# A change to a kernel

A Trainium2 kernel in raw Bass. Each change is traced through the code before it is run; then its result is given, and at the end why.

## The inputs

From the reference program:

~~~python
kernel_name = 'mk_adj_preln_d1_adj_r2_b0ef6a'
_drawn_inputs = setup_inputs
def setup_inputs(seed: int=0):
    np.random.seed(seed)
    _w = jnp.asarray
    def _rec_inputs():
        import jax
        import jax.numpy as jnp
        _gk = jax.random.key(seed)
        x = 7.22e-05 + 1 * jax.random.normal(jax.random.fold_in(_gk, 1), (8, 1024, 512), jnp.float32)
        _a = jax.random.bernoulli(jax.random.fold_in(_gk, 2), 0.0078125, (8, 1024, 1024))
        _a = jnp.logical_or(_a, jnp.swapaxes(_a, -1, -2))
        _a = jnp.logical_or(_a, jnp.eye(1024, dtype=bool))
        _af = _a.astype(jnp.float32)
        _af = _af * jax.random.uniform(jax.random.fold_in(_gk, 3), (8, 1024, 1024), jnp.float32, 0.05, 4.42607)
        adj = _af
        return (x, adj)
    x, adj = _rec_inputs()
    def _L0_gnn_setup():
        import jax, jax.numpy as jnp
        import numpy as np
        NUM_HEADS = 16
        key = jax.random.key(seed)
        ks = jax.random.split(key, 7)
        B, N, D = (16, 256, 512)
        return {'x': jax.random.normal(ks[0], (B, N, D), dtype=jnp.float32), 'spatial_encoding': jax.random.normal(ks[1], (B, N, N), dtype=jnp.float32), 'edge_encoding': jax.random.normal(ks[2], (B, N, N), dtype=jnp.float32), 'Wq': jax.random.normal(ks[3], (D, D), dtype=jnp.float32) * D ** (-0.5), 'Wk': jax.random.normal(ks[4], (D, D), dtype=jnp.float32) * D ** (-0.5), 'Wv': jax.random.normal(ks[5], (D, D), dtype=jnp.float32) * D ** (-0.5), 'Wo': jax.random.normal(ks[6], (D, D), dtype=jnp.float32) * D ** (-0.5)}
    _L0_gnn_all = _L0_gnn_setup()
    _L0_gnn_in = {k: v for k, v in _L0_gnn_all.items() if k in ('Wq', 'Wk', 'Wv', 'Wo')}
    del _L0_gnn_all
    return {'x': x, 'adj': adj, 'L0_gnn_Wq': _L0_gnn_in['Wq'], 'L0_gnn_Wk': _L0_gnn_in['Wk'], 'L0_gnn_Wv': _L0_gnn_in['Wv'], 'L0_gnn_Wo': _L0_gnn_in['Wo']}
def setup_inputs(seed=0):
    import zlib
    import numpy as np
    out = dict(_drawn_inputs(seed))
    spreads = {}
    factors = {'L0_gnn_Wq': 3.005, 'L0_gnn_Wk': 2.957}
    for name, (base, spread) in spreads.items():
        noise = np.random.default_rng([zlib.crc32(name.encode()), seed]).standard_normal(out[name].shape)
        drawn = base * np.exp(spread * noise) if base else spread * noise
        out[name] = jnp.asarray(drawn.astype(out[name].dtype))
    for name, factor in factors.items():
        out[name] = (out[name] * factor).astype(out[name].dtype)
    return out
~~~

## The kernel

This version passes the check below. Parts that the changes do not touch are left out, as marked.

~~~python
from contextlib import ExitStack
import concourse.bass as bass
from concourse import mybir
F32 = mybir.dt.float32
F32R = mybir.dt.float32r
ALU = mybir.AluOpType
ACT = mybir.ActivationFunctionType
P = 128
B, N, D = 8, 1024, 512
H = 16
HD = D // H
J = P // HD
G = H // J
T = N // P
KC = D // P
SLOTS = T * 8
BSLOTS = G * SLOTS
STEPS = G * T * J
EPS = 1e-5
SCALE = D ** -0.5
BIG = 3.0e38
T_LAG = 10
PV_LAG = 12
DVE_BLOCKS = (0, 3, 6)
TAIL = PV_LAG + 5
def plan():
    def four(s):
        return s, s + 1, s + 2, s + 3
    def two(s):
        return s, s, s + 1, s + 1
    parts = []
# ... lines 32 to 48 left out
        for unit, slots in sorted(where.items(), key=lambda kv: kv[1][0]):
# ... lines 50 to 52 left out
PLAN = plan()
def exists(g, unit, first, last):
    if first and g == 0 and (unit[0] == "o" or unit in (("rT", 1), ("rB", 1))):
        return False
    if first and g == 0 and unit == ("q", 1):
        return False
    return not (last and g == G - 1 and (unit == ("q", 0) or unit[0] in ("hT", "k", "vT", "v")))
def ranks(first, last):
    order = [(g, u) for _, g, u, p, _ in PLAN if p == 0 and exists(g, u, first, last)]
    return {x: n for n, x in enumerate(order)}
RANK = {(f, la): ranks(f, la) for f in (False, True) for la in (False, True)}
NORM_AT = [tuple(2 * SLOTS + 17 + 8 * t + n for n in (0, 1, 3)) for t in range(4)] + [
    tuple((G - 1) * SLOTS + 13 + 2 * (t - 4) + n for n in (0, 1, 4)) for t in range(4, T)]
INVERT_STEPS = 5
UNITS = len(RANK[False, False])
FIRST_UNITS = len(RANK[True, False])
HEAD = ([("hT", t) for t in range(4)] + [("k", 0)] + [("hT", t) for t in range(4, T)]
        + [("k", 1), ("q", 0), ("q", 1), ("vT", 0), ("v", 0), ("vT", 1), ("v", 1)])
SPLIT_AT = {0: "k", HEAD.index(("k", 0)): "q", HEAD.index(("q", 1)): "v"}
HEAD_UNITS = len(HEAD)
W_ORDER = "kvq"
FIRST_ORDER = "kqv"
SPLIT = ("hT", "k", "q")
HEAD_SPLITS = sum(u[0] in SPLIT for u in HEAD)
SPLITS = [x for x in RANK[False, False] if x[1][0] in SPLIT]
LACK = UNITS - FIRST_UNITS
def fed(b, g, unit):
    if unit == ("q", 1):
        return b, g
    return (b, g + 1) if g + 1 < G else (b + 1, 0)
def adj_gnn(nc, x, adj, wq, wk, wv, wo, ident_in, pick_in, out):
    with ExitStack() as ctx:
        def sb(name, shape, dt=F32):
            return ctx.enter_context(nc.sbuf_tensor(name, shape, dt))
        def psum(name, shape):
            return ctx.enter_context(nc.psum_tensor(name, shape, F32))
        def sem(name):
            return ctx.enter_context(nc.semaphore(name))
        ident = sb("ident", [P, P])
        pick = sb("pick", [32, 4, P], F32R)
        half = sb("half", [P, 1])
        w_part = sb("w_part", [P, 2, 2, KC, P], F32R)
        wo_sb = sb("wo_sb", [P, KC, D])
        xbuf = sb("xbuf", [P, 4, D])
# ... lines 97 to 100 left out
        hT_hi = sb("hT_hi", [P, KC, N], F32R)
# ... lines 102 to 106 left out
        v_sb = sb("v_sb", [P, 2, T, P])
# ... lines 108 to 113 left out
        rinv_parts = sb("rinv_parts", [P, 32], F32R)
        rT = sb("rT", [32, P], F32R)
        oT = sb("oT", [P, G, N])
        scores = psum("scores", [P, 2, N])
        blockT = psum("blockT", [P, 2, J * P])
        o_acc = psum("o_acc", [P, D])
        side = psum("side", [P, D])
        w_split = {n: nc.dram_tensor(f"w{n}_split", (P, 2, KC, D), F32, kind="Internal").ap() for n in "qkv"}
        def chunks(room):
            return room.rearrange("p a (c o) -> p (a c) o", o=D)
# ... lines 124 to 129 left out
        part = part_hi[:, :], part_lo[:, :]
        first_part = {("k", 0): part, ("q", 1): part,
                      ("q", 0): tuple(probs[:, 1, 0, c * D:(c + 1) * D].bitcast(F32R) for c in range(2)),
                      ("k", 1): tuple(probs[:, 1, 1, c * D:(c + 1) * D].bitcast(F32R) for c in range(2))}
# ... lines 134 to 136 left out
        w_lo_set = sem("w_lo_set")
# ... lines 138 to 151 left out
        side_computed = sem("side_computed")
        hi_split = sem("hi_split")
        side_retired = sem("side_retired")
# ... lines 155 to 168 left out
        def wait(eng, s, value):
            if not isinstance(value, int) or value > 0:
                eng.wait_ge(s, value)
        def wait_apart(eng, s, value):
            wait(eng, s, value)
            if not isinstance(value, int):
                eng.sem_inc(passed, 1)
        def unit_index(b, first, last, g, unit):
            r = RANK[first, last][g, unit]
            if first:
                return HEAD_UNITS + r
            return b * UNITS + (HEAD_UNITS - LACK) + r
        def split_index(b, g, unit):
            return HEAD_SPLITS - 1 + b * len(SPLITS) + SPLITS.index((g, unit))
        def w_slot(g, n):
            return (g * 3 + W_ORDER.index(n) - 3) % 2
        def w_count(b, g, n):
            return (b * (G * 3 // 2) + (g * 3 + W_ORDER.index(n) - 3) // 2 + 1) * 16
        def end_index(n):
            return (B - 1) * UNITS + (HEAD_UNITS - LACK) + len(RANK[False, True]) + n
        def brought(eng, i_tile, mi):
            if mi in DVE_BLOCKS:
                wait(eng, dve_brought, i_tile * len(DVE_BLOCKS) + DVE_BLOCKS.index(mi) + 1)
            else:
                acts = [m for m in range(8) if m not in DVE_BLOCKS]
                wait(eng, act_brought, i_tile * len(acts) + acts.index(mi) + 1)
        def bodies(eng, body, tail):
            body(0, True, False)
            with eng.Fori(1, B - 1) as b:
                body(b, False, False)
            body(B - 1, False, True)
            tail()
        def units_ending(kap, first, last):
            return [(g, u) for s, g, u, _, end in PLAN if s == kap and end and exists(g, u, first, last)]
        @block.sync
        def _(sp):
            def load_x(b, t, after_norm):
                if after_norm:
                    if t >= 4:
                        wait_apart(sp, y_stored[t % 4], (b * 2 + 1) * 16)
                sp.dma_start(xbuf[:, t % 4, :], x[b, t * P:(t + 1) * P, :]).then_inc(x_loaded[t % 4], 16)
            def load_w(g, n):
                slot = w_slot(g, n)
                sp.dma_start(w_part[:, slot].bitcast(F32), w_split[n][:, :, :, g * P:(g + 1) * P]).then_inc(w_loaded[slot], 16)
            def stack_k(buf, c, index, parts=part):
                hi, lo = parts
                wait_apart(sp, side_retired, index + 1)
                for j in range(J):
                    for quad, rows in enumerate((hi, lo, hi, lo)):
                        sp.dma_start(k_stack[quad * HD:(quad + 1) * HD, buf, j, c * D:(c + 1) * D].bitcast(F32),
                                     rows[j * HD:(j + 1) * HD, :].bitcast(F32)).then_inc(k_stacked[c][j], 16)
            def stack_q(c, index, used, parts=part):
                hi, lo = parts
                wait_apart(sp, side_retired, index + 1)
                wait_apart(sp, qk_done, used)
                for j in range(J):
                    for quad, rows in enumerate((hi, hi, lo, lo)):
                        sp.dma_start(q_stack[quad * HD:(quad + 1) * HD, j, c * D:(c + 1) * D].bitcast(F32),
                                     rows[j * HD:(j + 1) * HD, :].bitcast(F32)).then_inc(q_stacked[c][j], 16)
            def keep_w(n):
                i = FIRST_ORDER.index(n)
                for half_of, done in enumerate((w_hi_set, w_lo_set)):
                    wait(sp, done, i + 1)
                    sp.dma_start(w_split[n][:, half_of], w_first[n][half_of].bitcast(F32)).then_inc(w_kept[n], 16)
            def store_y(b, t, index):
                wait_apart(sp, side_retired, index + 1)
                sp.dma_start(out[b, t * P:(t + 1) * P, :], xbuf[:, t % 4, :]).then_inc(y_stored[t % 4], 16)
            sp.dma_start(ident[:, :], ident_in).then_inc(const_loaded, 16)
            for t in range(4):
                load_x(0, t, False)
# ... lines 239 to 242 left out
            for t in range(4, T):
                wait(sp, side_computed, HEAD.index(("hT", t - 4)) + 1)
                load_x(0, t, False)
            stack_k(0, 0, HEAD.index(("k", 0)))
# ... lines 247 to 250 left out
            stack_k(0, 1, HEAD.index(("k", 1)), first_part["k", 1])
            wait(sp, side_computed, HEAD.index(("q", 1)) + 1)
            wait(sp, w_kept["q"], 32)
            stack_q(0, HEAD.index(("q", 0)), 0, first_part["q", 0])
# ... lines 255 to 257 left out
            keep_w("v")
            sp.dma_start(wo_sb[:, :, :], wo.rearrange("(c p) o -> p c o", p=P)).then_inc(wo_loaded, 16)
            wait(sp, w_kept["v"], 32)
            load_w(1, "v")
            wait(sp, side_computed, HEAD.index(("vT", 1)) + 1)
            def body(b, first, last):
                for kap in range(BSLOTS):
                    g, lam = kap // SLOTS, kap % SLOTS
                    for gu, u in units_ending(kap - 1, first, last):
                        index = unit_index(b, first, last, gu, u)
                        bf, gf = fed(b, gu, u)
                        if u in (("k", 1), ("q", 1), ("vT", 1)):
                            nb, ng, nn = bf, gf, {"k": "q", "vT": "k", "q": "v"}[u[0]]
                            if u[0] != "k":
                                nb, ng = (bf, gf + 1) if gf + 1 < G else (bf + 1, 0)
                            if not (last and (ng == 0)):
                                wait_apart(sp, side_computed, index + 1)
                                load_w(ng, nn)
                        if u[0] == "k":
                            stack_k((gu + 1) % 2, u[1], index)
                        if u[0] == "q":
                            stack_q(u[1], index, b * STEPS + gu * T * J + (T * J // 2 if u[1] == 0 else 0))
                        if u[0] == "o":
                            store_y(b - 1, u[1], index)
                            if u[1] < 4:
                                load_x(b - 1, u[1] + 4, True)
                        if u[0] == "hT" and u[1] < 4:
                            wait_apart(sp, side_computed, index + 1)
                            load_x(b + 1, u[1] + 4, False)
                    if g == G - 1 and not last and lam % 8 == 7:
                        t = lam // 8
                        wait_apart(sp, max_done, b * STEPS + (g * T + t) * J + J)
                        sp.dma_start(adj_sb[:, t, :], adj[b + 1, t * P:(t + 1) * P, :]).then_inc(adj_loaded[t], 16)
                    if g == 1 and lam in (10, 12, 14, 16) and not last:
                        t = (lam - 10) // 2
                        if not first:
                            wait_apart(sp, y_stored[t], b * 2 * 16)
                        load_x(b + 1, t, False)
                    if g == G - 1 and lam in (52, 54, 56, 58):
                        t = (lam - 52) // 2
                        if last:
                            wait_apart(sp, y_stored[t], b * 2 * 16)
                        else:
                            wait_apart(sp, side_computed, unit_index(b, first, last, g, ("hT", t + 4)) + 1)
                        load_x(b, t, True)
            def tail():
                for t in range(T):
                    store_y(B - 1, t, end_index(2 + t))
                    if t < 4:
                        load_x(B - 1, t + 4, True)
                for i in range(4):
                    wait_apart(sp, y_stored[i], B * 2 * 16)
            bodies(sp, body, tail)
        @block.tensor
        def _(pe):
            def side_part(b, g, unit, p, end, index, head=False):
                kind, c = unit
                if p == 0:
                    wait(pe, side_retired, index)
                if kind == "hT":
                    wait(pe, normed, b * T + c + 1)
                    for i in range(KC):
                        last = nc.tensor.transpose(side[:, i * P:(i + 1) * P],
                                                   xbuf[:, c % 4, i * P:(i + 1) * P], ident[:, :])
                elif kind in ("k", "q", "vT"):
                    n = kind[0]
                    slot = w_slot(g, n)
                    if head:
                        if p == 0:
                            wait(pe, w_hi_set, FIRST_ORDER.index(n) + 1)
                            wait(pe, w_lo_set, FIRST_ORDER.index(n) + 1)
                        weights = [w_first[n][w][:, p, 0:P] for w in range(2)]
                    else:
                        if p == 0 and unit != ("q", 1):
                            wait(pe, w_loaded[slot], w_count(b, g, n))
                        weights = [w_part[:, slot, w, p, :] for w in range(2)]
                    for i, (w, h) in enumerate(((0, hT_hi), (0, hT_lo), (1, hT_hi))):
                        last = nc.tensor.matmul(side[:, :], weights[w], h[:, p, c * D:(c + 1) * D],
                                                start=p == 0 and i == 0, stop=p == KC - 1 and i == 2)
                elif kind == "v":
                    for i in range(4):
                        last = nc.tensor.transpose(side[:, i * P:(i + 1) * P], v_sb[:, g % 2, c * 4 + i, :],
                                                   ident[:, :])
                elif kind == "rT":
                    wait(pe, r_ready, b * G * 2 + g * 2 + c + 1)
                    last = nc.tensor.transpose(side[0:32, 0:P], rinv_parts[:, :].bitcast(F32), ident[:, :])
                elif kind == "rB":
                    for i in range(4):
                        last = nc.tensor.matmul(side[:, i * P:(i + 1) * P], pick[:, i, :], rT[:, :],
                                                start=True, stop=True)
                elif kind == "o":
                    if p == 0 and c == 0:
                        wait(pe, wo_loaded, 16)
                    last = nc.tensor.matmul(side[:, :], oT[:, p, c * P:(c + 1) * P], wo_sb[:, p, :],
                                            start=p == 0, stop=p == KC - 1)
                if end:
                    last.then_inc(side_computed, 1)
            def transposes(tile, t, mi):
                if mi == 0:
                    wait(pe, exp_done, tile * J + J)
                if mi >= 2:
                    brought(pe, tile, mi - 2)
                else:
                    brought(pe, tile - 1, mi + 6)
                for j in range(J):
                    last = nc.tensor.transpose(blockT[:, mi % 2, j * P:(j + 1) * P],
                                               probs[:, t % 2, j, mi * P:(mi + 1) * P], ident[:, :])
                last.then_inc(block_done, 1)
            def products(tile, half_index, gi, t, mi):
                brought(pe, tile, mi)
                if mi == 0 and t % 4 == 0:
                    wait(pe, o_brought, half_index)
                for j in range(J):
                    last = nc.tensor.matmul(o_acc[j * HD:(j + 1) * HD, (t % 4) * P:(t % 4 + 1) * P],
                                            v_sb[:, gi % 2, mi, j * HD:(j + 1) * HD],
                                            probsT[:, mi % 4, j * P:(j + 1) * P],
                                            start=mi == 0, stop=mi == 7, tile_position=(0, j * HD))
                last.then_inc(pv_done, 1)
            wait(pe, const_loaded, 16)
            for n, unit in enumerate(HEAD):
                for p in range(1 if unit[0] in ("hT", "v") else 4):
                    side_part(0, 0, unit, p, unit[0] in ("hT", "v") or p == 3, n, head=True)
            def body(b, first, last):
                for kap in range(BSLOTS + (TAIL if last else 0)):
                    g, t, mi = kap // SLOTS, kap % SLOTS // 8, kap % 8
                    if kap < BSLOTS and mi % 2 == 0:
                        j = mi // 2
                        s = kap // 2
                        if t == 0:
                            for c in range(2):
                                wait(pe, k_stacked[c][j], (b * G + g + 1) * 16 * 4)
                        if t % 4 == 0:
                            wait(pe, q_stacked[t // 4][j], (b * G + g + 1) * 16 * 4)
                        wait(pe, exp_done, b * STEPS + s - 1)
                        for c in range(2):
                            mm = nc.tensor.matmul(scores[:, s % 2, c * D:(c + 1) * D],
                                                  q_stack[:, j, t * P:(t + 1) * P],
                                                  k_stack[:, g % 2, j, c * D:(c + 1) * D], start=True, stop=True)
                        mm.then_inc(qk_done, 1)
                    i = kap - T_LAG
                    if not (first and i < 0) and i < BSLOTS:
                        transposes(b * G * T + i // 8, i // 8 % T, i % 8)
                    for s, gu, u, p, end in PLAN:
                        if s != kap or not exists(gu, u, first, last):
                            continue
                        if u[0] == "hT":
                            bb, gg = b + 1, 0
                        elif u[0] in ("k", "q", "vT", "v"):
                            bb, gg = fed(b, gu, u)
                        elif u in (("rT", 1), ("rB", 1)):
                            bb, gg = b, gu - 1
                        else:
                            bb, gg = b, gu
                        side_part(bb, gg, u, p, end, unit_index(b, first, last, gu, u))
                    if kap % 2 == PV_LAG % 2:
                        continue
                    for i in (kap - PV_LAG - 1, kap - PV_LAG):
                        if not (first and i < 0) and i < BSLOTS:
                            products(b * G * T + i // 8, b * G * 2 + i // 32, i // SLOTS % G, i // 8 % T, i % 8)
            def tail():
                for n, unit in enumerate([("rT", 1), ("rB", 1)] + [("o", t) for t in range(T)]):
                    for p in range(4 if unit[0] == "o" else 1):
                        side_part(B - 1, G - 1, unit, p, unit[0] != "o" or p == 3, end_index(n))
            wait(pe, pick_set, 1)
            bodies(pe, body, tail)
        @block.scalar
        def _(act):
            def retire(b, g, unit, index, hi=part[0], head=False):
                kind, c = unit
                if kind == "hT":
                    act.wait_ge(side_computed, index + 1)
                    nc.scalar.activation(hT_hi[:, :, c * P:(c + 1) * P],
                                         side[:, :].rearrange("p (i n) -> p i n", i=KC), ACT.Relu
                                         ).then_inc(hi_split, 1)
                elif kind == "vT":
                    act.wait_ge(side_computed, index + 1)
                    nc.scalar.activation(v_sb[:, g % 2, c * 4:(c + 1) * 4, :],
                                         side[:, :].rearrange("p (i n) -> p i n", i=4), ACT.Copy
                                         ).then_inc(side_retired, 1)
                elif kind == "v":
                    act.wait_ge(side_computed, index + 1)
                    nc.scalar.activation(v_sb[:, g % 2, c * 4:(c + 1) * 4, :],
                                         side[:, :].rearrange("p (i n) -> p i n", i=4), ACT.Copy
                                         ).then_inc(side_retired, 1)
                elif kind == "k":
                    act.wait_ge(side_computed, index + 1)
                    if head:
                        wait(act, w_lo_set, c)
                    elif c == 0:
                        stacked(q_stacked[1], b * G + g)
                    else:
                        stacked(k_stacked[0], b * G + g + 1)
                    nc.scalar.activation(hi, side[:, :], ACT.Copy).then_inc(hi_split, 1)
                elif kind == "q":
                    act.wait_ge(side_computed, index + 1)
                    if head:
                        if c == 0:
                            wait(act, w_lo_set, 1)
                        else:
                            stacked(k_stacked[0], 1)
                    else:
                        stacked(k_stacked[1] if c == 0 else q_stacked[0], b * G + g + 1)
                    nc.scalar.activation(hi, side[:, :], ACT.Copy, scale=SCALE / 2).then_inc(hi_split, 1)
            def stacked(parts, count):
                for j in range(J):
                    wait(act, parts[j], count * 16 * 4)
            def bring(tile, mi):
                act.wait_ge(block_done, tile * 8 + mi + 1)
                wait(act, pv_done, tile * 8 + mi - 3)
                nc.scalar.activation(probsT[:, mi % 4, :], blockT[:, mi % 2, :], ACT.Copy).then_inc(act_brought, 1)
            def bring_o(half_index, pv_count, o_used):
                act.wait_ge(pv_done, pv_count)
                wait(act, side_computed, o_used)
                nc.scalar.activation(oT[:, half_index // 2 % G, half_index % 2 * D:(half_index % 2 + 1) * D],
                                     o_acc[:, :], ACT.Copy).then_inc(o_brought, 1)
            def split_w(n):
                wait(act, w_arrived[n], 16)
                if n == "v":
                    wait(act, w_kept["k"], 32)
                nc.scalar.activation(w_first[n][0], w_whole[n], ACT.Copy).then_inc(w_hi_set, 1)
            for n, unit in enumerate(HEAD):
                if n in SPLIT_AT:
                    split_w(SPLIT_AT[n])
                retire(0, 0, unit, n, first_part.get(unit, part)[0], head=True)
            def body(b, first, last):
                for kap in range(BSLOTS + (TAIL if last else 0)):
                    g, t, mi = kap // SLOTS, kap % SLOTS // 8, kap % 8
                    i = kap - T_LAG
                    if i % 8 not in DVE_BLOCKS and not (first and i < 0) and i < BSLOTS:
                        bring(b * G * T + i // 8, i % 8)
                    if kap < BSLOTS and mi % 2 == 1:
                        j, s = mi // 2, kap // 2
                        act.wait_ge(max_done, b * STEPS + s + 1)
                        if j == 0:
                            wait(act, block_done, (b * G * T + g * T + t - 1) * 8)
                        nc.scalar.activation(probs[:, t % 2, j, :], scores[:, s % 2, :], ACT.Exp,
                                             bias=neg_max[:, g % 2, t * J + j:t * J + j + 1], scale=-1.0,
                                             accum_out=row_sum[:, g % 2, t * J + j:t * J + j + 1]
                                             ).then_inc(exp_done, 1)
                    i = kap - PV_LAG
                    if i % 32 == 31 and not (first and i < 0) and i < BSLOTS:
                        hh = i // 32
                        o_used = 0
                        if hh in (0, 1) and not first:
                            o_used = unit_index(b, first, last, 0, ("o", 4 * hh + 3)) + 1
                        bring_o(hh, (b * BSLOTS) + i + 1, o_used)
                    for gu, u in units_ending(kap, first, last):
                        bb, gg = fed(b, gu, u) if u[0] in ("k", "q", "vT", "v") else (b, gu)
                        retire(bb, gg, u, unit_index(b, first, last, gu, u))
            bodies(act, body, lambda: None)
        @block.vector
        def _(dve):
            def norm_stats(b, t):
                slot = t % 4
                wait_apart(dve, moments_done, b * T + t)
                dve.wait_ge(x_loaded[slot], norm_loads(b, t))
                nc.vector.bn_stats(stats[:, :], xbuf[:, slot, :]).then_inc(stats_done, 1)
            def norm_moments(b, t):
                slot = t % 4
                wait_apart(dve, stats_done, b * T + t + 1)
                nc.vector.bn_aggr(moments[:, slot, :], stats[:, :]).then_inc(moments_done, 1)
            def norm_loads(b, t):
                before = 0 if isinstance(b, int) and b == 0 else 4 * b - 2
                return (before + t // 4 + 1) * 16
            def normalise(b, t):
                slot = t % 4
                dve.wait_ge(rstd_done, b * T + t + 1)
                nc.vector.tensor_scalar(xbuf[:, slot, :], xbuf[:, slot, :], moments[:, slot, 0:1],
                                        rstd[:, slot:slot + 1], ALU.subtract, ALU.mult).then_inc(normed, 1)
            def retire(b, g, unit, index, split=0, parts=part):
                kind, c = unit
                if kind in ("k", "q"):
                    dve.wait_ge(hi_split, split + 1)
                    nc.vector.scalar_tensor_tensor(parts[1], side[:, :], 1.0 if kind == "k" else SCALE / 2,
                                                   parts[0].bitcast(F32), ALU.mult, ALU.subtract
                                                   ).then_inc(side_retired, 1)
                elif kind == "hT":
                    dve.wait_ge(hi_split, split + 1)
                    nc.vector.scalar_tensor_tensor(hT_lo[:, :, c * P:(c + 1) * P],
                                                   side[:, :].rearrange("p (i n) -> p i n", i=KC), 0.0,
                                                   hT_hi[:, :, c * P:(c + 1) * P].bitcast(F32),
                                                   ALU.max, ALU.subtract).then_inc(side_retired, 1)
                elif kind == "rT":
                    dve.wait_ge(side_computed, index + 1)
                    nc.vector.tensor_copy(rT[:, :], side[0:32, 0:P]).then_inc(side_retired, 1)
                elif kind == "rB":
                    dve.wait_ge(side_computed, index + 1)
                    dve.wait_ge(o_brought, (b * G + g) * 2 + c + 1)
                    o_half = oT[:, g % G, c * D:(c + 1) * D]
                    nc.vector.tensor_tensor(o_half, side[:, :], o_half, ALU.mult).then_inc(side_retired, 1)
                elif kind == "o":
                    dve.wait_ge(side_computed, index + 1)
                    dve.wait_ge(x_loaded[c % 4], sum_loads(b, c))
                    nc.vector.tensor_tensor(xbuf[:, c % 4, :], side[:, :], xbuf[:, c % 4, :],
                                            ALU.add).then_inc(side_retired, 1)
            def sum_loads(b, t):
                if isinstance(b, int) and b == B - 1:
                    return (b * 4 + 2 + t // 4 + 1) * 16
                return (b * 4 + 4 + t // 4 + 1) * 16
            def invert(b, g, c, transposed, step):
                half_index = (b * G + g) * 2 + c
                cols = slice(16 * c, 16 * c + 16)
                rinv_hi = rinv_parts[:, 0:16]
                rinv_lo = rinv_parts[:, 16:32]
                rinv = rinv_lo.bitcast(F32)
                if step > 0:
                    dve.wait_ge(r_step, half_index * 5 + 1 + step)
                if step == 0:
                    dve.wait_ge(exp_done, (b * G + g) * T * J + 16 * (c + 1))
                    wait(dve, side_computed, transposed)
                    nc.vector.reciprocal(rinv, row_sum[:, g % 2, cols]).then_inc(r_step, 1)
                    nc.vector.tensor_scalar(keep[:, :], neg_max[:, g % 2, cols], 0.0, None,
                                            ALU.not_equal).then_inc(r_step, 1)
# ... lines 571 to 573 left out
                if step == 2:
                    nc.vector.tensor_tensor(rinv, rinv, keep[:, :], ALU.mult).then_inc(r_step, 1)
                if step == 3:
                    nc.vector.tensor_copy(rinv_hi, rinv).then_inc(r_step, 1)
                if step == 4:
                    nc.vector.tensor_tensor(rinv_lo, rinv, rinv_hi.bitcast(F32), ALU.subtract).then_inc(r_ready, 1)
            nc.vector.memset(half[:, :], -0.5).then_inc(half_set, 1)
            def split_w(n):
                dve.wait_ge(w_hi_set, FIRST_ORDER.index(n) + 1)
                nc.vector.tensor_tensor(w_first[n][1], w_whole[n], w_first[n][0].bitcast(F32), ALU.subtract
                                        ).then_inc(w_lo_set, 1)
            def retire_head(n):
                unit = HEAD[n]
                retire(0, 0, unit, n, sum(u[0] in SPLIT for u in HEAD[:n]), first_part.get(unit, part))
            norm_stats(0, 0)
            norm_moments(0, 0)
            for t in range(4):
                if t < 3:
                    norm_stats(0, t + 1)
                    norm_moments(0, t + 1)
                normalise(0, t)
            retire_head(0)
            split_w("k")
            retire_head(1)
            norm_stats(0, 4)
            norm_moments(0, 4)
            retire_head(2)
            normalise(0, 4)
            norm_stats(0, 5)
            norm_moments(0, 5)
            retire_head(3)
            normalise(0, 5)
            norm_stats(0, 6)
            norm_moments(0, 6)
            retire_head(4)
            normalise(0, 6)
            norm_stats(0, 7)
            norm_moments(0, 7)
            normalise(0, 7)
            split_w("q")
            dve.wait_ge(pick_loaded, 16)
            nc.vector.tensor_copy(pick[:, :, :], pick_whole).then_inc(pick_set, 1)
            for n in range(5, HEAD_UNITS):
                if n in SPLIT_AT:
                    split_w(SPLIT_AT[n])
                retire_head(n)
            def body(b, first, last):
                for kap in range(BSLOTS + (TAIL if last else 0)):
                    g, t, mi = kap // SLOTS, kap % SLOTS // 8, kap % 8
                    lam = kap % SLOTS
                    if kap < BSLOTS and mi % 2 == 0:
                        j, s = mi // 2, kap // 2
                        wait_apart(dve, qk_done, b * STEPS + s + 1)
                        if g == 0 and j == 0:
                            wait_apart(dve, adj_loaded[t], (b + 1) * 16)
                        nc.vector.tensor_tensor_reduce(
                            out=scores[:, s % 2, :], in0=scores[:, s % 2, :], in1=adj_sb[:, t, :], scale=-2.0,
                            scalar=BIG, op0=ALU.add, op1=ALU.min,
                            accum_out=neg_max[:, g % 2, t * J + j:t * J + j + 1]).then_inc(max_done, 1)
                    i = kap - T_LAG
                    if i % 8 in DVE_BLOCKS and not (first and i < 0) and i < BSLOTS:
                        tile, m = b * G * T + i // 8, i % 8
                        dve.wait_ge(block_done, tile * 8 + m + 1)
                        wait(dve, pv_done, tile * 8 + m - 3)
                        nc.vector.tensor_copy(probsT[:, m % 4, :], blockT[:, m % 2, :]).then_inc(dve_brought, 1)
                    for s, gu, u, _, _ in PLAN:
                        step = kap - (s - INVERT_STEPS - 1)
                        if u[0] == "rT" and 0 <= step < INVERT_STEPS and exists(gu, u, first, last):
                            gg = gu - 1 if u[1] == 1 else gu
                            invert(b, gg, u[1], rt_last(b, first, last, gu, u), step)
                    step = kap - (BSLOTS + 7)
                    if last and 0 <= step < INVERT_STEPS:
                        invert(b, G - 1, 1, unit_index(b, first, last, G - 1, ("rT", 0)) + 1, step)
                    if not last:
                        for t2, slots in enumerate(NORM_AT):
                            for step, s in zip((norm_stats, norm_moments, normalise), slots):
                                if s == kap:
                                    step(b + 1, t2)
                    for gu, u in units_ending(kap, first, last):
                        bb, gg = (b, gu)
                        if u[0] in ("k", "q", "vT", "v"):
                            bb, gg = fed(b, gu, u)
                        elif u[0] == "hT":
                            bb = b + 1
                        elif u[0] == "rB" and u[1] == 1:
                            bb, gg = (b, gu - 1) if gu > 0 else (b - 1, G - 1)
                        elif u[0] == "o":
                            bb = b - 1
                        retire(bb, gg, u, unit_index(b, first, last, gu, u),
                               split_index(b, gu, u) if u[0] in SPLIT else 0)
            def rt_last(b, first, last, gu, u):
                if u == ("rT", 0):
                    if first and gu == 0:
                        return 0
                    return unit_index(b, first, last, gu, ("rT", 1)) + 1
                if gu > 0:
                    return unit_index(b, first, last, gu - 1, ("rT", 0)) + 1
                return b * UNITS + (HEAD_UNITS - LACK) - (UNITS - RANK[False, False][G - 1, ("rT", 0)]) + 1
            def tail():
                retire(B - 1, G - 1, ("rT", 1), end_index(0))
                retire(B - 1, G - 1, ("rB", 1), end_index(1))
                for t in range(T):
                    retire(B - 1, G - 1, ("o", t), end_index(2 + t))
            bodies(dve, body, tail)
        @block.gpsimd
        def _(pool):
            pool.wait_ge(half_set, 1)
            with pool.Fori(0, B) as b:
                for t in range(T):
                    slot = t % 4
                    wait_apart(pool, moments_done, b * T + t + 1)
                    nc.gpsimd.tensor_scalar(var_eps[:, slot:slot + 1], moments[:, slot, 1:2], EPS, None,
                                            ALU.add).then_inc(eps_added, 1)
                    pool.wait_ge(eps_added, b * T + t + 1)
                    nc.gpsimd.tensor_tensor(rstd[:, slot:slot + 1], var_eps[:, slot:slot + 1], half[:, :],
                                            ALU.pow).then_inc(rstd_done, 1)
def kernel(x, adj, L0_gnn_Wq, L0_gnn_Wk, L0_gnn_Wv, L0_gnn_Wo):
# ... lines 691 to 693 left out
    pick = np.zeros((2, 4, J, 4, J, HD), np.float32)
# ... lines 695 to 705 left out
    aps = [nc.dram_tensor(n, a.shape, mybir.dt.from_np(a.dtype), kind="ExternalInput").ap() for n, a in arrays.items()]
    out = nc.dram_tensor("out", (B, N, D), F32, kind="ExternalOutput").ap()
# ... lines 708 to 711 left out
~~~

## The check

Each version is built for the chip and then run in the instruction-level simulator with its race detector on. The run must end, and the outputs must be finite and agree with the reference within bounds. A version can fail by a data race, a semaphore race, a deadlock, NaN or inf, wrong values, a read of memory that it has not written, or a refusal by the build. The simulator fills memory that was never written with NaN and refuses most reads of bytes that still belong to an earlier tile.

## Change 1, to the kernel above

~~~diff
--- before.py
+++ after.py
@@ -68,8 +68,10 @@
 FIRST_UNITS = len(RANK[True, False])
 HEAD = ([("hT", t) for t in range(4)] + [("k", 0)] + [("hT", t) for t in range(4, T)]
         + [("k", 1), ("q", 0), ("q", 1), ("vT", 0), ("v", 0), ("vT", 1), ("v", 1)])
-SPLIT_AT = {0: "k", HEAD.index(("k", 0)): "q", HEAD.index(("q", 1)): "v"}
+SPLIT_AT = {2: "k", HEAD.index(("k", 0)): "q", HEAD.index(("q", 1)): "v"}
 HEAD_UNITS = len(HEAD)
+END = ([("o", t) for t in range(4)] + [("rT", 1), ("rB", 1)]
+       + [("o", t) for t in range(4, T)])
 W_ORDER = "kvq"
 FIRST_ORDER = "kqv"
 SPLIT = ("hT", "k", "q")
@@ -184,8 +186,14 @@
             return (g * 3 + W_ORDER.index(n) - 3) % 2
         def w_count(b, g, n):
             return (b * (G * 3 // 2) + (g * 3 + W_ORDER.index(n) - 3) // 2 + 1) * 16
-        def end_index(n):
-            return (B - 1) * UNITS + (HEAD_UNITS - LACK) + len(RANK[False, True]) + n
+        def end_index(unit):
+            return (B - 1) * UNITS + (HEAD_UNITS - LACK) + len(RANK[False, True]) + END.index(unit)
+        def score_bank(n):
+            return scores[:, n % 4 // 2, n % 2 * D:(n % 2 + 1) * D]
+        def head_bank(n):
+            return score_bank(n) if HEAD[n][0] in SPLIT else side[:, :]
+        def end_bank(unit):
+            return score_bank(unit[1]) if unit[0] == "o" else side[:, :]
         def brought(eng, i_tile, mi):
             if mi in DVE_BLOCKS:
                 wait(eng, dve_brought, i_tile * len(DVE_BLOCKS) + DVE_BLOCKS.index(mi) + 1)
@@ -302,7 +310,7 @@
                         load_x(b, t, True)
             def tail():
                 for t in range(T):
-                    store_y(B - 1, t, end_index(2 + t))
+                    store_y(B - 1, t, end_index(("o", t)))
                     if t < 4:
                         load_x(B - 1, t + 4, True)
                 for i in range(4):
@@ -310,14 +318,14 @@
             bodies(sp, body, tail)
         @block.tensor
         def _(pe):
-            def side_part(b, g, unit, p, end, index, head=False):
+            def side_part(b, g, unit, p, end, index, head=False, bank=side[:, :], behind=0):
                 kind, c = unit
                 if p == 0:
-                    wait(pe, side_retired, index)
+                    wait(pe, side_retired, index - behind)
                 if kind == "hT":
                     wait(pe, normed, b * T + c + 1)
                     for i in range(KC):
-                        last = nc.tensor.transpose(side[:, i * P:(i + 1) * P],
+                        last = nc.tensor.transpose(bank[:, i * P:(i + 1) * P],
                                                    xbuf[:, c % 4, i * P:(i + 1) * P], ident[:, :])
                 elif kind in ("k", "q", "vT"):
                     n = kind[0]
@@ -332,23 +340,23 @@
                             wait(pe, w_loaded[slot], w_count(b, g, n))
                         weights = [w_part[:, slot, w, p, :] for w in range(2)]
                     for i, (w, h) in enumerate(((0, hT_hi), (0, hT_lo), (1, hT_hi))):
-                        last = nc.tensor.matmul(side[:, :], weights[w], h[:, p, c * D:(c + 1) * D],
+                        last = nc.tensor.matmul(bank[:, :], weights[w], h[:, p, c * D:(c + 1) * D],
                                                 start=p == 0 and i == 0, stop=p == KC - 1 and i == 2)
                 elif kind == "v":
                     for i in range(4):
-                        last = nc.tensor.transpose(side[:, i * P:(i + 1) * P], v_sb[:, g % 2, c * 4 + i, :],
+                        last = nc.tensor.transpose(bank[:, i * P:(i + 1) * P], v_sb[:, g % 2, c * 4 + i, :],
                                                    ident[:, :])
                 elif kind == "rT":
                     wait(pe, r_ready, b * G * 2 + g * 2 + c + 1)
-                    last = nc.tensor.transpose(side[0:32, 0:P], rinv_parts[:, :].bitcast(F32), ident[:, :])
+                    last = nc.tensor.transpose(bank[0:32, 0:P], rinv_parts[:, :].bitcast(F32), ident[:, :])
                 elif kind == "rB":
                     for i in range(4):
-                        last = nc.tensor.matmul(side[:, i * P:(i + 1) * P], pick[:, i, :], rT[:, :],
+                        last = nc.tensor.matmul(bank[:, i * P:(i + 1) * P], pick[:, i, :], rT[:, :],
                                                 start=True, stop=True)
                 elif kind == "o":
                     if p == 0 and c == 0:
                         wait(pe, wo_loaded, 16)
-                    last = nc.tensor.matmul(side[:, :], oT[:, p, c * P:(c + 1) * P], wo_sb[:, p, :],
+                    last = nc.tensor.matmul(bank[:, :], oT[:, p, c * P:(c + 1) * P], wo_sb[:, p, :],
                                             start=p == 0, stop=p == KC - 1)
                 if end:
                     last.then_inc(side_computed, 1)
@@ -376,7 +384,8 @@
             wait(pe, const_loaded, 16)
             for n, unit in enumerate(HEAD):
                 for p in range(1 if unit[0] in ("hT", "v") else 4):
-                    side_part(0, 0, unit, p, unit[0] in ("hT", "v") or p == 3, n, head=True)
+                    side_part(0, 0, unit, p, unit[0] in ("hT", "v") or p == 3, n, head=True, bank=head_bank(n),
+                              behind=3 if unit[0] in SPLIT else 0)
             def body(b, first, last):
                 for kap in range(BSLOTS + (TAIL if last else 0)):
                     g, t, mi = kap // SLOTS, kap % SLOTS // 8, kap % 8
@@ -415,29 +424,35 @@
                         if not (first and i < 0) and i < BSLOTS:
                             products(b * G * T + i // 8, b * G * 2 + i // 32, i // SLOTS % G, i // 8 % T, i % 8)
             def tail():
-                for n, unit in enumerate([("rT", 1), ("rB", 1)] + [("o", t) for t in range(T)]):
+                for unit in END:
+                    behind = {("o", 1): 1, ("o", 2): 2, ("o", 3): 3}.get(unit, 0)
+                    if unit in (("o", 5), ("o", 6), ("o", 7)):
+                        behind = unit[1] - 4
+                    if unit[0][0] == "r":
+                        behind = 4 if unit == ("rT", 1) else 0
                     for p in range(4 if unit[0] == "o" else 1):
-                        side_part(B - 1, G - 1, unit, p, unit[0] != "o" or p == 3, end_index(n))
+                        side_part(B - 1, G - 1, unit, p, unit[0] != "o" or p == 3, end_index(unit),
+                                  bank=end_bank(unit), behind=behind)
             wait(pe, pick_set, 1)
             bodies(pe, body, tail)
         @block.scalar
         def _(act):
-            def retire(b, g, unit, index, hi=part[0], head=False):
+            def retire(b, g, unit, index, hi=part[0], head=False, bank=side[:, :]):
                 kind, c = unit
                 if kind == "hT":
                     act.wait_ge(side_computed, index + 1)
                     nc.scalar.activation(hT_hi[:, :, c * P:(c + 1) * P],
-                                         side[:, :].rearrange("p (i n) -> p i n", i=KC), ACT.Relu
+                                         bank[:, :].rearrange("p (i n) -> p i n", i=KC), ACT.Relu
                                          ).then_inc(hi_split, 1)
                 elif kind == "vT":
                     act.wait_ge(side_computed, index + 1)
                     nc.scalar.activation(v_sb[:, g % 2, c * 4:(c + 1) * 4, :],
-                                         side[:, :].rearrange("p (i n) -> p i n", i=4), ACT.Copy
+                                         bank[:, :].rearrange("p (i n) -> p i n", i=4), ACT.Copy
                                          ).then_inc(side_retired, 1)
                 elif kind == "v":
                     act.wait_ge(side_computed, index + 1)
                     nc.scalar.activation(v_sb[:, g % 2, c * 4:(c + 1) * 4, :],
-                                         side[:, :].rearrange("p (i n) -> p i n", i=4), ACT.Copy
+                                         bank[:, :].rearrange("p (i n) -> p i n", i=4), ACT.Copy
                                          ).then_inc(side_retired, 1)
                 elif kind == "k":
                     act.wait_ge(side_computed, index + 1)
@@ -447,7 +462,7 @@
                         stacked(q_stacked[1], b * G + g)
                     else:
                         stacked(k_stacked[0], b * G + g + 1)
-                    nc.scalar.activation(hi, side[:, :], ACT.Copy).then_inc(hi_split, 1)
+                    nc.scalar.activation(hi, bank[:, :], ACT.Copy).then_inc(hi_split, 1)
                 elif kind == "q":
                     act.wait_ge(side_computed, index + 1)
                     if head:
@@ -457,7 +472,7 @@
                             stacked(k_stacked[0], 1)
                     else:
                         stacked(k_stacked[1] if c == 0 else q_stacked[0], b * G + g + 1)
-                    nc.scalar.activation(hi, side[:, :], ACT.Copy, scale=SCALE / 2).then_inc(hi_split, 1)
+                    nc.scalar.activation(hi, bank[:, :], ACT.Copy, scale=SCALE / 2).then_inc(hi_split, 1)
             def stacked(parts, count):
                 for j in range(J):
                     wait(act, parts[j], count * 16 * 4)
@@ -478,7 +493,7 @@
             for n, unit in enumerate(HEAD):
                 if n in SPLIT_AT:
                     split_w(SPLIT_AT[n])
-                retire(0, 0, unit, n, first_part.get(unit, part)[0], head=True)
+                retire(0, 0, unit, n, first_part.get(unit, part)[0], head=True, bank=head_bank(n))
             def body(b, first, last):
                 for kap in range(BSLOTS + (TAIL if last else 0)):
                     g, t, mi = kap // SLOTS, kap % SLOTS // 8, kap % 8
@@ -524,31 +539,31 @@
                 dve.wait_ge(rstd_done, b * T + t + 1)
                 nc.vector.tensor_scalar(xbuf[:, slot, :], xbuf[:, slot, :], moments[:, slot, 0:1],
                                         rstd[:, slot:slot + 1], ALU.subtract, ALU.mult).then_inc(normed, 1)
-            def retire(b, g, unit, index, split=0, parts=part):
+            def retire(b, g, unit, index, split=0, parts=part, bank=side[:, :]):
                 kind, c = unit
                 if kind in ("k", "q"):
                     dve.wait_ge(hi_split, split + 1)
-                    nc.vector.scalar_tensor_tensor(parts[1], side[:, :], 1.0 if kind == "k" else SCALE / 2,
+                    nc.vector.scalar_tensor_tensor(parts[1], bank[:, :], 1.0 if kind == "k" else SCALE / 2,
                                                    parts[0].bitcast(F32), ALU.mult, ALU.subtract
                                                    ).then_inc(side_retired, 1)
                 elif kind == "hT":
                     dve.wait_ge(hi_split, split + 1)
                     nc.vector.scalar_tensor_tensor(hT_lo[:, :, c * P:(c + 1) * P],
-                                                   side[:, :].rearrange("p (i n) -> p i n", i=KC), 0.0,
+                                                   bank[:, :].rearrange("p (i n) -> p i n", i=KC), 0.0,
                                                    hT_hi[:, :, c * P:(c + 1) * P].bitcast(F32),
                                                    ALU.max, ALU.subtract).then_inc(side_retired, 1)
                 elif kind == "rT":
                     dve.wait_ge(side_computed, index + 1)
-                    nc.vector.tensor_copy(rT[:, :], side[0:32, 0:P]).then_inc(side_retired, 1)
+                    nc.vector.tensor_copy(rT[:, :], bank[0:32, 0:P]).then_inc(side_retired, 1)
                 elif kind == "rB":
                     dve.wait_ge(side_computed, index + 1)
                     dve.wait_ge(o_brought, (b * G + g) * 2 + c + 1)
                     o_half = oT[:, g % G, c * D:(c + 1) * D]
-                    nc.vector.tensor_tensor(o_half, side[:, :], o_half, ALU.mult).then_inc(side_retired, 1)
+                    nc.vector.tensor_tensor(o_half, bank[:, :], o_half, ALU.mult).then_inc(side_retired, 1)
                 elif kind == "o":
                     dve.wait_ge(side_computed, index + 1)
                     dve.wait_ge(x_loaded[c % 4], sum_loads(b, c))
-                    nc.vector.tensor_tensor(xbuf[:, c % 4, :], side[:, :], xbuf[:, c % 4, :],
+                    nc.vector.tensor_tensor(xbuf[:, c % 4, :], bank[:, :], xbuf[:, c % 4, :],
                                             ALU.add).then_inc(side_retired, 1)
             def sum_loads(b, t):
                 if isinstance(b, int) and b == B - 1:
@@ -584,7 +599,7 @@
                                         ).then_inc(w_lo_set, 1)
             def retire_head(n):
                 unit = HEAD[n]
-                retire(0, 0, unit, n, sum(u[0] in SPLIT for u in HEAD[:n]), first_part.get(unit, part))
+                retire(0, 0, unit, n, sum(u[0] in SPLIT for u in HEAD[:n]), first_part.get(unit, part), head_bank(n))
             norm_stats(0, 0)
             norm_moments(0, 0)
             for t in range(4):
@@ -593,27 +608,24 @@
                     norm_moments(0, t + 1)
                 normalise(0, t)
             retire_head(0)
+            retire_head(1)
             split_w("k")
-            retire_head(1)
-            norm_stats(0, 4)
-            norm_moments(0, 4)
             retire_head(2)
-            normalise(0, 4)
-            norm_stats(0, 5)
-            norm_moments(0, 5)
             retire_head(3)
-            normalise(0, 5)
-            norm_stats(0, 6)
-            norm_moments(0, 6)
-            retire_head(4)
-            normalise(0, 6)
-            norm_stats(0, 7)
-            norm_moments(0, 7)
-            normalise(0, 7)
+            for t in range(4, T):
+                norm_stats(0, t)
+                norm_moments(0, t)
+                if t > 4:
+                    normalise(0, t - 1)
+                if t == 6:
+                    retire_head(4)
+            normalise(0, T - 1)
+            for n in range(5, 9):
+                retire_head(n)
             split_w("q")
             dve.wait_ge(pick_loaded, 16)
             nc.vector.tensor_copy(pick[:, :, :], pick_whole).then_inc(pick_set, 1)
-            for n in range(5, HEAD_UNITS):
+            for n in range(9, HEAD_UNITS):
                 if n in SPLIT_AT:
                     split_w(SPLIT_AT[n])
                 retire_head(n)
@@ -670,10 +682,8 @@
                     return unit_index(b, first, last, gu - 1, ("rT", 0)) + 1
                 return b * UNITS + (HEAD_UNITS - LACK) - (UNITS - RANK[False, False][G - 1, ("rT", 0)]) + 1
             def tail():
-                retire(B - 1, G - 1, ("rT", 1), end_index(0))
-                retire(B - 1, G - 1, ("rB", 1), end_index(1))
-                for t in range(T):
-                    retire(B - 1, G - 1, ("o", t), end_index(2 + t))
+                for unit in END:
+                    retire(B - 1, G - 1, unit, end_index(unit), bank=end_bank(unit))
             bodies(dve, body, tail)
         @block.gpsimd
         def _(pool):
~~~

### Trace

1. The diff in order.
   - `SPLIT_AT` key 0 becomes 2 (order of weight splits).
   - `END` is new: o0–o3, rT1, rB1, o4–o7.
   - `end_index` takes a unit. `score_bank`, `head_bank` and `end_bank` are new; `score_bank` points into PSUM `scores`, the other two into `scores` or `side`.
   - Sync tail: the index of `store_y`.
   - PE `side_part`: `bank` and `behind`, with the wait `side_retired >= index - behind`.
   - PE head: `head_bank(n)`, with behind 3 for units in `SPLIT`.
   - PE tail: `END` order, with behind set per unit.
   - ACT `retire` and head: reads `bank`.
   - DVE `retire`, `retire_head`: reads `bank`. The head's order of norms, splits and retires changes.
   - DVE tail: `END` order.

2. Numbering of `HEAD`: hT0–hT3 are n=0–3, k0 is 4, hT4–hT7 are 5–8, k1 is 9, q0 is 10, q1 is 11, vT0 12, v0 13, vT1 14, v1 15. `SPLIT_AT` is {2: "k", 4: "q", 11: "v"}. `SPLIT` holds hT, k and q, so n=0–11 use score banks and n=12–15 use `side`.

3. Are the four banks distinct and legal? `score_bank(n)` gives `scores[:, n % 4 // 2, n % 2 * D:...]`: n=0 → [0, 0:512], 1 → [0, 512:1024], 2 → [1, 0:512], 3 → [1, 512:1024]. Each is 512 fp32, 2 KiB, one bank. The result is an AP of [128, 512], so `bank[:, :]` and the rearrange keep their shapes. Legal for PE writes and for ACT/DVE reads.

4. Is a bank reused before it is drained? Unit n reuses the bank of n-4, whose retirement makes the count n-3. The wait is `wait(pe, side_retired, index - behind)` = n-3. DVE retires n=0–11 in order, so n=4 waits 1, n=8 waits 5, n=11 waits 8. ACT's read of a bank precedes the DVE retire through `hi_split`. Bank reuse is covered.

5. Did the old wait also cover operands in SBUF? The old wait was `side_retired >= index`, so for k0 it was 4: all of hT0–hT3 retired. The matmul of k0 reads `h[:, p, c * D:(c + 1) * D]` with c=0, columns 0–511 of `hT_hi` and `hT_lo`. These columns are written by four units: `hT_hi[:, :, c * P:(c + 1) * P]` on ACT, and the same slice of `hT_lo` on DVE, for c=0..3. The new wait is 4-3=1, meaning hT0 only.

6. Does another wait of k0 supply the rest? In the head branch with p==0 it waits `w_hi_set >= 1` and `w_lo_set >= 1`.
   - The first `w_lo_set` increment is DVE's `split_w("k")`, placed after `retire_head(0)` and `retire_head(1)` and before `retire_head(2)` and `retire_head(3)`. It proves hT0 and hT1.
   - The first `w_hi_set` increment is ACT's `split_w("k")` at n==2, before ACT retires hT2 and hT3.
   - PE's earlier waits are `const_loaded`, which orders `ident`, `normed` up to 4, which order xbuf and not hT, and `side_retired` values 0 or below for n=0–3, which are skipped.
   
   So nothing makes PE wait for ACT's write of `hT_hi[:, :, 256:512]` or DVE's write of `hT_lo[:, :, 256:512]`. The read at p=0 and these writes are unordered.

7. Could timing always hide this? DVE increments `w_lo_set` and only then starts hT2's `scalar_tensor_tensor`, followed by hT3's. PE can start k0 on that increment. The first three matmuls read `hT_hi`, `hT_lo`, `hT_hi` over all 512 columns, while two DVE instructions over [128, 512] are still to run. The overlap occurs on the natural schedule, and no schedule orders the accesses by semaphore. The bytes have not been written before this point, so the read could also be one of unwritten memory; the missing order is the root of both.

8. k1, n=9: it reads columns 512–1023, written by n=5–8, and needs 9 retired. It waits 6 and `w_lo_set >= 1`, which is long met. Units 6, 7 and 8 are uncovered, so the same fault appears again.

9. q0, n=10: it needs hT0–hT3, count 4, and waits 7: covered. q1, n=11: it waits 8 but needs 9; `w_lo_set >= 2` comes from `split_w("q")`, now after `retire_head` 5–8, which closes it. vT0 waits 12 with behind 0, so all hT are in place. Only k0 and k1 fail.

10. Does the head's new DVE order stall? `norm_stats(0, 4)` needs the x load that waits for `side_computed >= 1`, done by PE alone. `retire_head(4)` at t==6 needs `hi_split` 5. ACT reaches k0 after `split_w("q")`, which waits for an arriving load, and `wait(act, w_lo_set, 0)` is skipped. PE needs `w_lo_set` 1 for k0, issued by DVE before retire 2. DVE's retire 5 needs hT4 normed, and `normalise(0, 4)` ran at t=5. PE's q0 needs `w_lo_set` 2, which follows retire 8 and does not depend on q0. No cycle shows; the left-out sync lines cannot be checked.

11. Do the first scores collide with the head's banks? Step s=0 writes banks 0 and 1, s=1 banks 2 and 3. PE has already passed vT0's wait of 12, so n=8–11 are drained. Closed.

12. The tail, with E the index of o0. o0 waits E, o1 waits E+1-1=E, o2 and o3 likewise E. They use four different score banks. Their operands `oT` columns 0–511 were scaled by the rB0 unit, retired before E. The last exponentials were waited for by PE through `exp_done` ahead of the final probability transposes. rT1 at E+4 with behind 4 waits E and uses `side`, free by then, and it also waits `r_ready`. rB1 waits E+5, so `rT` has been written. o4 waits E+6, after rB1 scaled the second half; o5–o7 wait E+6 as well. Banks 0–3 are drained by E+4. This use of `behind` keeps operand dependences.

13. Stores and loads in the tail: `store_y` waits `end_index(("o", t)) + 1`. o4 on DVE needs x tile 4, loaded after the store of o0, which needs only o0's retire. DVE's order follows `END`, so indices and counts agree.

14. Ranking: the unordered read of `hT_hi`/`hT_lo` columns 256–511 by k0 comes first and exists on every schedule. k1's repeats it. An unwritten read would be the consequence of the same missing wait, so the forecast is a data race in the head.

Verdict before the run: it fails with a data race (chance of passing: 4 in 100).

### Result

The version failed with a data race.

~~~text
RaceCondition: Single-core race (core 0)
READ(hT_hi) without proper synchronization with prior op WRITE(hT_hi) which is Activation instruction #4, but this READ is only synchronized with Activation instructions through #3.
Prior Instruction I-13515 : ACT Activation wait:S[side_computed]>=3 out=[dt.float32r@hT_hi_set+256:[[4096, 128], [1024, 4], [1, 128]]] in=[dt.float32@scores_set+1024:[[2048, 128], [1, 512]], 0, 1, 0] func=ActivationFunctionType.Relu  update:S[hi_split]++1
Current Instruction I-1488 :  PE Matmult wait:S[w_lo_set]>=1 out=[dt.float32@scores_set:[[2048, 128], [1, 512]]] in=[dt.float32r@hT_hi_set:[[4096, 128], [1, 512]], dt.float32r@k_stack_set+4096:[[8192, 128], [1, 128]]] start_tensor_calc=True stop_tensor_calc=False tile_size=(128, 128) tile_position=(0, 0) 
~~~

## Trying a fix

Steps 5 to 7 found it: I-13515 (`side_computed` >= 3, offset 256) is hT2's activation #4; I-1488 (`w_lo_set` >= 1) is k0's matmul, ordered through #3. Step 8 adds k1. Both need `side_retired` at their full index, so `behind` must exclude them; `q` stays covered.

~~~diff
--- before.py
+++ after.py
@@ -386,5 +386,5 @@
                 for p in range(1 if unit[0] in ("hT", "v") else 4):
                     side_part(0, 0, unit, p, unit[0] in ("hT", "v") or p == 3, n, head=True, bank=head_bank(n),
-                              behind=3 if unit[0] in SPLIT else 0)
+                              behind=3 if unit[0] in ("hT", "q") else 0)
             def body(b, first, last):
                 for kap in range(BSLOTS + (TAIL if last else 0)):
~~~

k0 now waits 4 and k1 waits 9, so each follows every `hT_hi` and `hT_lo` write it reads. DVE retires units 2 and 3 before needing k0, and 5 to 8 before k1, so neither wait forms a cycle. The remaining risk is `split_w("q")`, now after `retire_head(8)`: k1's ACT write to `probs` may precede its read of `w_whole`. Its placement is left out, but the wait on `w_lo_set` 1 makes a separate room likely. Chance of passing: 83 in 100.

The patched version passed the check.

The pass confirms that the head ends with waits of 4 and 9, with no race and values within bounds; the patched version was not run on a chip. It cures the fault for k0 and k1 and adds no order beyond their operands. Both keep their score banks but give up running behind earlier retirements; hT and q keep `behind` 3. No run tested k1's part alone. The forecast's room for `w_whole` guesses at left-out lines; the run reported no race there.

## Why change 1 failed

The deciding rule, from the message and the code, is that a read on one engine needs a wait that covers every write on another engine to the bytes it reads. Before the change, `wait(pe, side_retired, index)` served two purposes for k0 and k1: the bank was free, and the earlier hT units were in SBUF.

The Trainium skill's architecture overview calls unsynchronised concurrent access a real hazard, so a chip could compute k from stale columns (not run).

The trace in hindsight. Steps 5 and 6 decided it for k0, and they hold. The second fault, in step 8, was not reached by the message; the patched version closes it as well. Step 9's clearance of q0 and q1 fits the pass, which keeps `behind` 3 for q. Step 10 left the unseen sync lines open; the patched version has the same DVE order with longer PE waits and ends, which settles that doubt for the simulator. The tail of steps 12 and 13 is unchanged in the patched version. The remark of step 7 on unwritten bytes was not tested.

To carry over. When a wait on a retirement counter is relaxed because outputs now rotate over several banks, check for each kind of unit whether that wait also ordered its SBUF operands, and count which producers the remaining waits cover.
